# A change to a kernel

A Trainium2 kernel in Tile. Each change is traced through the code before it is run; then its result is given, and at the end why.

## The inputs

From the reference program:

~~~python
kernel_name = 'mk_decoder_postln_d2_seqx_r8_e5da28'
~~~

The reference program's inputs, by name, type and shape:

~~~text
x: float32 [4, 512, 128]
ctx_1024: float32 [4, 154, 128]
mask_BxS2_ik1: int32 [4, 154]
L0_attn_qkv_weight: float32 [384, 128]
L0_attn_qkv_weight_mask: float32 [384, 128]
L0_attn_out_weight: float32 [128, 128]
L0_attn_out_weight_mask: float32 [128, 128]
L0_attn_out_bias: float32 [128]
L0_attn_out_bias_mask: float32 [128]
L0_xattn_ln1_g: float32 [128]
L0_xattn_ln1_b: float32 [128]
L0_xattn_ln2_g: float32 [128]
L0_xattn_ln2_b: float32 [128]
L0_xattn_Wq: float32 [128, 1024]
L0_xattn_Wkv: float32 [128, 2048]
L0_xattn_Wo: float32 [1024, 128]
L0_ffn_router_w: float32 [16, 128]
L0_ffn_router_bias: float32 [16]
L0_ffn_up_proj: float32 [16, 128, 64]
L0_ffn_gate_proj: float32 [16, 128, 64]
L0_ffn_down_proj: float32 [16, 64, 128]
L0_ffn_sh_gate: float32 [128, 128]
L0_ffn_sh_up: float32 [128, 128]
L0_ffn_sh_down: float32 [128, 128]
L1_attn_Wq: float32 [128, 1024]
L1_attn_Wk: float32 [128, 1024]
L1_attn_Wv: float32 [128, 1024]
L1_attn_Wbeta: float32 [128, 16]
L1_attn_b_beta: float32 [16]
L1_attn_Wout: float32 [1024, 128]
L1_xattn_Wx: float32 [128, 128]
L1_xattn_bx: float32 [128]
L1_xattn_Wy: float32 [128, 128]
L1_xattn_by: float32 [128]
L1_xattn_Wv: float32 [128, 128]
L1_xattn_bv: float32 [128]
L1_ffn_Wr: float32 [8, 128]
L1_ffn_W1: float32 [8, 128, 512]
L1_ffn_b1: float32 [8, 512]
L1_ffn_Wo: float32 [512, 128]
L1_ffn_bo: float32 [128]
L1_ffn_gamma: float32 [128]
L1_ffn_beta: float32 [128]
~~~

## The kernel

This version passes the check below. Parts that the changes do not touch are left out, as marked.

~~~python
import itertools
import math
from contextlib import ExitStack
import concourse.bass as bass
import concourse.tile as tile
from concourse import mybir
from concourse._compat import with_exitstack
from concourse.masks import make_identity
F32 = mybir.dt.float32
F32R = mybir.dt.float32r
BF16 = mybir.dt.bfloat16
I32 = mybir.dt.int32
AF = mybir.ActivationFunctionType
ALU = mybir.AluOpType
AX = mybir.AxisListType
PSUM = bass.MemoryType.PSUM
P = 128
B = 4
T = 512
NT = T // P
S2 = 154
NC = B * S2
H = 16
KV = T + S2
KC = KV // 6
HC = S2 // 2
class _Skew:
    def __init__(self):
        self.now, self.due = 0, {}
    def later(self, steps, fn):
        self.due.setdefault(self.now + steps, []).append(fn)
    def step(self):
        self.now += 1
        for fn in self.due.pop(self.now, []):
            fn()
    def drain(self):
        while self.due:
            self.step()
@with_exitstack
def decoder_kernel(ctx: ExitStack, tc: tile.TileContext, a: dict, out: bass.AP):
    nc = tc.nc
    mm = nc.tensor.matmul
    const = ctx.enter_context(tc.tile_pool(name="const", bufs=1))
    res = ctx.enter_context(tc.tile_pool(name="res", bufs=1))
    small = ctx.enter_context(tc.tile_pool(name="small", bufs=4))
    def load(name, shape, src=None, pool=const, tag=None):
        t = pool.tile(shape, F32, tag=tag or name, name=name)
        nc.sync.dma_start(out=t, in_=a[name] if src is None else src)
        return t
    def load_row(name, n, pool=const):
        return load(name, [P, n], a[name].partition_broadcast(P), pool)
    def load_chunks(name, c, pool, tag=None):
        return load(name, [P, c, P], a[name].rearrange("(c p) d -> p c d", p=P), pool, tag)
    X = []
    for b in range(B):
        t = res.tile([P, NT, P], F32, tag=f"x{b}", name=f"x_in{b}")
        nc.sync.dma_start(
            out=t, in_=a["x"][b * T : (b + 1) * T, :].rearrange("(n p) d -> p n d", p=P)
        )
        X.append(t)
        if b == 0:
            s2_weights, s1_stack = ExitStack(), ExitStack()
            w2p = s2_weights.enter_context(tc.tile_pool(name="w2", bufs=1, side="right", reuse_waits="tile"))
# ... lines 64 to 71 stand in the diff
    nc.sync.dma_start(
        out=ctx_sb[:, 0:4, :], in_=a["ctx"][0 : 4 * P, :].rearrange("(n p) d -> p n d", p=P)
    )
    CR = NC - 4 * P
    nc.sync.dma_start(out=ctx_sb[0:CR, 4, :], in_=a["ctx"][4 * P : NC, :])
    ln1_g, ln1_b, ln2_g, ln2_b = (load(n, [P, 1]) for n in ("ln1_g", "ln1_b", "ln2_g", "ln2_b"))
    x_wq = load("x_wq", [P, 1024], pool=w2p)
    x_wk = load("x_wk", [P, 1024], a["x_wkv"][:, 0:1024], w2p)
    x_wv = load("x_wv", [P, 1024], a["x_wkv"][:, 1024:2048], w2p)
    x_wo = load_chunks("x_wo", 8, w2p)
    router_w = load("router_w", [P, 16], pool=w2p)
    router_b = load_row("router_b", 16, w2p)
    sh_gate = load("sh_gate", [P, P], pool=w2p)
    sh_up = load("sh_up", [P, P], pool=w2p)
    sh_down = load("sh_down", [P, P], pool=w2p)
    d_wb = load("d_wb", [P, H])
    d_bb = load_row("d_bb", H)
# ... lines 89 to 94 left out
    mhalf = const.tile([P, H], F32, tag="mhalf", name="mhalf")
    nc.gpsimd.memset(mhalf, -0.5)
    phalf = const.tile([P, H], F32, tag="phalf", name="phalf")
# ... lines 98 to 122 left out
    def norm_stats(src, n, eps, rows=P):
        st = small.tile([P, NT, 6], F32, tag="ln_st", name="ln_st")
        mv = small.tile([P, NT, 2], F32, tag="ln_mv", name="ln_mv")
# ... lines 126 to 129 left out
        ve = small.tile([P, NT], F32, tag="ln_ve", name="ln_ve")
        nc.gpsimd.tensor_scalar(ve[:rows, :n], mv[:rows, :n, 1], eps, None, ALU.add)
# ... lines 132 to 140 left out
    def layer_norm(dst, src, n, eps, rows=P):
        steps = norm_stats(src, n, eps, rows)
# ... lines 143 to 149 left out
        for _ in range(wait):
            yield
        apply(dst)
    def copy(dst, src):
        nc.sync.dma_start(out=dst.bitcast(I32), in_=src.bitcast(I32))
    def run(*gens):
        for g in gens:
            for _ in g:
                pass
    def transposed(psb, pool, x, k, bufs=None):
# ... lines 160 to 169 left out
    def split(pool, x, name, bufs=None, tag=None):
# ... lines 171 to 173 left out
        nc.vector.tensor_tensor(lo, x, hi, ALU.subtract)
# ... lines 175 to 177 left out
        mm(dst, ah, bh, start=True, stop=False)
        mm(dst, ah, bl, start=False, stop=False)
        mm(dst, al, bh, start=False, stop=True)
    s12 = ExitStack()
    w12 = s12.enter_context(tc.tile_pool(name="w12", bufs=1, side="right", reuse_waits="tile"))
    ctxT = const.tile([P, NC], F32, tag="ctxT", name="ctxT")
    ctxnT = w12.tile([P, NC], F32, tag="ctxnT", name="ctxnT")
    spare, ends, lns, kvs = [], [], {}, {}
    def bank(shape, name):
        return spare[0].tile(shape, F32, tag=spare[1], name=name)
    def step_ends():
        ends[:] = [x for x in ends if next(x, ends) is not ends]
    def context(dst):
        for k0, k1 in ((0, 4 * P), (4 * P, NC)):
# ... lines 192 to 201 left out
            else:
                nc.vector.tensor_scalar(dst[:, k0:k1], pc, ln1_g, ln1_b, ALU.mult, ALU.add)
# ... lines 204 to 207 left out
    def normed(b):
        ln = w12.tile([P, NT, P], F32, tag="ln", name=f"s2_ln{b}")
        lns[b] = ln
        yield from norm_steps(ln, X[b])
    def latents(b):
        ln = lns.pop(b)
        kv = w12.tile([P, KV], F32, tag="kv", name=f"s2_kv{b}")
# ... lines 215 to 219 left out
        nc.vector.tensor_scalar(
            kv[:, 0:T], pl.rearrange("p n t -> p (n t)"), ln2_g, ln2_b, ALU.mult, ALU.add
        )
        yield
        kvs[b] = split(w12, kv, f"s2kv{b}", tag="kv2")
        yield
    s23 = ExitStack()
# ... lines 227 to 236 stand in the diff
        def gated(dst, m, wt):
            nc.vector.scalar_tensor_tensor(dst, m, 0.0, wt, ALU.is_gt, ALU.mult)
        wg = s1_in.tile([P, 3 * P], F32, tag="wg", name="wg")
        sel = {}
        def select(g):
            for name, us in (("kh", (0, 2)), ("kl", (1,)), ("qh", (0, 1)), ("ql", (2,))):
                f = s1_in.tile([P, 4, 4, 8], F32, tag="self", name=f"self_{name}{g}", bufs=2)
# ... lines 244 to 246 left out
                        out=f[:, :, u, :], in_=f[:, :, u, :], pattern=[[-8, 4], [-1, 8]],
                        compare_op=ALU.not_equal, fill=1.0, base=-32 * g, channel_multiplier=1,
                    )
                t = s1_in.tile([P, P], F32R, tag=f"sel_{name}{g}", name=f"sel_{name}{g}")
                nc.scalar.copy(t, f.rearrange("p j u d -> p (j u d)"))
                sel[name, g] = t
        ones = s1_in.tile([P, 1], F32, tag="ones", name="ones")
# ... lines 254 to 266 stand in the diff
            for u in range(2):
                nc.gpsimd.affine_select(
                    out=r32[:, :, u], in_=r32[:, :, u], pattern=[[-32, 4]],
                    compare_op=ALU.not_equal, fill=1.0, base=-24 - u, channel_multiplier=1,
                )
# ... lines 272 to 289 stand in the diff
            px = bank([P, NT, P], f"s1_px{b}")
            for i in range(NT):
                nc.tensor.transpose(px[:, i, :], X[b][:, i, :], ident)
            yield
            xh = w.tile([P, T], F32R, tag="xh", name=f"s1_xh{b}")
            xl = w.tile([P, T], F32R, tag="xl", name=f"s1_xl{b}")
            nc.scalar.copy(xh, px.rearrange("p n t -> p (n t)"))
            yield
            nc.vector.tensor_tensor(xl, px.rearrange("p n t -> p (n t)"), xh, ALU.subtract)
            yield
            for i, n in enumerate("kq"):
# ... lines 301 to 309 left out
                nc.vector.scalar_tensor_tensor(l, pq, f, h, ALU.mult, ALU.subtract)
                qk[b, n] = h, l
                yield
            pv = bank([P, NT, P], f"s1_pv{b}")
            for i in range(NT):
                mm3(
                    pv[:, i, :], tuple(t[:, i * P : (i + 1) * P] for t in (xh, xl)),
# ... lines 317 to 327 stand in the diff
            for n, dst in (("k", Ks), ("q", Qs)):
                ps = bank([P, T], f"s1_s{n}{k}")
                mm(ps, sel[n + "h", g], qk[b, n][0], start=True, stop=False)
                mm(ps, sel[n + "l", g], qk[b, n][1], start=False, stop=True)
                yield
                t = w.tile([P, T], F32R, tag=f"{n}s", name=f"s1_{n}s{k}", bufs=3)
                if n == "k":
                    nc.scalar.activation(t, ps, AF.Identity, bias=ones)
                else:
                    nc.scalar.copy(t, ps)
                dst[k] = t
                yield
                yield
        def maxima():
# ... lines 342 to 353 stand in the diff
        def top(k, nm):
            mp = NM[k % 2]
            nc.vector.tensor_copy(mp[:, :, :, 24], nm)
# ... lines 357 to 363 stand in the diff
                    start=True, stop=True,
# ... lines 365 to 464 stand in the diff
                tt = slice(2 * i, 2 * i + 2)
                nc.vector.tensor_tensor(y[:, tt, :], pr, X[b][:, tt, :], ALU.add)
# ... lines 467 to 495 stand in the diff
            next(first)
        gated(wg, qkv_m, qkv_w)
        wg2 = split(s1_in, wg, "wg2")
        select(0)
        ones_rows()
        run(first, stack(0))
        gated(wo, out_m, out_w)
        gated(gb, out_bm, out_b)
        zeros(0)
        select(1)
        x_w2 = []
        for t, n in ((x_wq, "xq"), (x_wk, "xk"), (x_wv, "xv")):
            hi, lo = (
                w12.tile([P, 1024], F32R, tag=f"{n}_{i}", name=f"{n}_{i}") for i in "hl"
            )
            nc.scalar.copy(hi, t)
# ... lines 512 to 532 stand in the diff
            if k % 4 == 1 and k // 4 + 1 < B:
                steps.append(project(k // 4 + 1))
            elif k in (3, 10):
                steps.append(context(ctxT if k == 3 else ctxnT))
                steps.append(iter(range(6)))
            elif k == 11:
                steps.append(latents(0))
                steps.append(iter(range(9)))
            else:
                steps.append(iter(range(12)))
            if k == 6:
                ends.append(normed_context())
            if k == 8:
                ends.append(normed(0))
# ... lines 547 to 555 stand in the diff
            return tuple(
                w.tile([P, 2, n], F32R, tag=k, name=f"s2_{k}{p}") for k, n in (("KN", KV), ("QN", T))
            )
        kqn = [kq_tiles(0)]
        KA, QA = [], []
        for i in range(5):
# ... lines 562 to 565 left out
        VS, VL = [], []
        for i in range(2):
            t = w.tile([KC, 6, 2, 3, 64], F32R, tag=f"VS{i}", name=f"s2_VS{i}")
            nc.gpsimd.memset(t[:, :, :, 1, :].bitcast(F32), 1.0)
            VS.append(t)
# ... lines 571 to 575 left out
        spare[:] = psa, "a"
        def keys(p):
            b, m = p // 8, p % 8
            kv2 = kvs[b]
            cols = slice(m * P, (m + 1) * P)
            KN, QN = kqn.pop() if kqn else kq_tiles(p)
            for i in range(2):
                ks = slice(i * HK, min(KV, (i + 1) * HK))
# ... lines 584 to 588 left out
                nc.vector.tensor_tensor(KN[:, 1, ks], pk, KN[:, 0, ks], ALU.subtract)
                yield
            for u in range(2):
                r, ka = slice(64 * u, 64 * u + 64), KA[(2 * p + u) % 5]
# ... lines 593 to 604 left out
            nc.vector.scalar_tensor_tensor(
                QN[:, 1, :], pq, 0.125, QN[:, 0, :], ALU.mult, ALU.subtract
            )
            for u in range(2):
                r, qa = slice(64 * u, 64 * u + 64), QA[(2 * p + u) % 5]
# ... lines 610 to 618 left out
        def vals(p):
# ... lines 620 to 622 left out
            vc = slice(m * P, (m + 2) * P)
            for c2 in range(3):
                pv = bank([KC, 2, 4, 64], f"s2_pv{p}_{c2}")
                for i in range(2):
                    c = 2 * c2 + i
                    mm3(
                        pv[:, i].rearrange("p h d -> p (h d)"),
# ... lines 630 to 633 left out
                pvv = pv.rearrange("p i (r u) d -> p (i r) u d", u=2)
                cr = slice(4 * c2, 4 * c2 + 4)
                vh = VS[g].rearrange("p c r x d -> p (c r) x d")[:, cr, 0:3:2, :]
                nc.scalar.copy(vh, pvv)
                yield
                nc.vector.tensor_tensor(
                    VL[g].rearrange("p c r x d -> p (c r) x d")[:, cr, 0:3:2, :], pvv, vh, ALU.subtract
                )
                yield
        def maxima(p):
            m2 = small.tile([P, NT, 2, 2], F32, tag="m2", name=f"s2_m2{p}")
            for u in range(2):
                ka, qa = KA[(2 * p + u) % 5], QA[(2 * p + u) % 5]
                for qt in range(NT):
                    for i in range(2):
                        ks = slice(i * HK, min(KV, (i + 1) * HK))
                        at, tag = (psc, "c") if p == 0 and qt % 2 else (psm, "m")
                        sm = at.tile(
                            [P, ks.stop - ks.start], F32, tag=tag, name=f"s2_sm{p}_{u}{qt}{i}"
                        )
                        mm(
                            sm, qa[:, 0, qt * P : (qt + 1) * P], ka[:, 0, ks],
                            start=True, stop=True,
                        )
                        nc.vector.tensor_reduce(m2[:, qt, u, i : i + 1], sm, AX.X, ALU.max)
                        yield
            nm = small.tile([P, NT, 2], F32, tag="nm", name=f"s2_nm{p}")
            nc.vector.tensor_reduce(nm, m2, AX.X, ALU.max, negate=True)
            mb = small.tile([P, NT, 2, 2], BF16, tag="mb", name=f"s2_mb{p}")
            nc.vector.tensor_copy(mb[:, :, :, 0], nm)
            nc.vector.tensor_tensor(mb[:, :, :, 1], nm, mb[:, :, :, 0], ALU.subtract)
            yield
            yield
            pm = psm.tile([4, NT, P], F32, tag="m", name=f"s2_pm{p}")
            for qt in range(NT):
                mm(
                    pm[:, qt, :], mb[:, qt].rearrange("p u i -> p (u i)"), ident_b,
                    start=True, stop=True,
                )
            yield
            if p == 0:
# ... lines 675 to 681 stand in the diff
        late_e, late_h, late_l, acc = [], [], [], {}
        def weights(h, c2):
            n_ = f"{h}_{c2}"
            ka, qa = KA[h % 5], QA[h % 5]
            tag = ("x_wq", "x_wk", "x_wv")[(3 * h + c2) % 3]
            e = w2p.tile([KC, 2, T], F32, tag=tag, name=f"s2_e{n_}")
            for i in range(2):
                c = 2 * c2 + i
                ks = slice(c * KC, (c + 1) * KC)
                ps = psa.tile([KC, T], F32, tag="a", name=f"s2_st{n_}{i}")
                mm(ps, ka[:, 0, ks], qa[:, 0, :], start=True, stop=False)
                mm(ps, ka[0:66, 1, ks], qa[0:66, 1, :], start=False, stop=True)
                nc.scalar.activation(e[:, i, :], ps, AF.Exp)
                yield
            late_e.append((h, c2, e))
        def parts():
            h, c2, e = late_e.pop(0)
            el = w.tile([KC, 2, T], F32R, tag="el", name=f"s2_el{h}_{c2}", bufs=3)
            eh = w.tile([KC, 2, T], F32R, tag="eh", name=f"s2_eh{h}_{c2}", bufs=3)
            nc.scalar.copy(eh, e)
            nc.gpsimd.tensor_tensor(el, e, eh, ALU.subtract)
            late_h.append((h, c2, eh, 3 * h + c2))
            late_l.append((h, c2, el, 3 * h + c2))
        def operand(h):
            g, j = (h // 4) % 2, h % 4
            c0 = 64 * (j % 2)
            return tuple(
                t.rearrange("p c r x d -> p c r (x d)")[:, :, j // 2, c0 : c0 + P]
                for t in (VS[g], VL[g])
            )
        def values_h():
            h, c2, eh, _ = late_h.pop(0)
            if c2 == 0:
                acc[h] = psc.tile([P, T], F32, tag="c", name=f"s2_acc{h}")
            vs, vl = operand(h)
            for i in range(2):
                c = 2 * c2 + i
                mm(acc[h], vs[:, c], eh[:, i, :], start=(c == 0), stop=False)
                mm(acc[h], vl[:, c], eh[:, i, :], start=False, stop=False)
        def values_l():
            h, c2, el, _ = late_l.pop(0)
            vs, vl = operand(h)
            for i in range(2):
                c = 2 * c2 + i
                mm(acc[h], vs[:, c], el[:, i, :], start=False, stop=(c == 5))
            if c2 == 2:
                ends.append(finish(h))
        def finish(h):
            p = h // 2
            b, m = p // 8, p % 8
            lo, hi = slice(0, 64), slice(64, 128)
            if h % 2 == 0:
                outs[p] = w12.tile([P, T], F32, tag="oT", name=f"s2_oT{p}", bufs=4), w12.tile(
                    [P, T], F32, tag="rT", name=f"s2_rT{p}", bufs=2
                )
                r, s = lo, hi
            else:
                r, s = hi, lo
            a_ = acc.pop(h)
            o, rT = outs[p]
            nc.scalar.copy(rT[r], a_[s])
            yield
            nc.scalar.copy(o[r], a_[r])
            if h % 2 == 0:
                return
            for i in range(8):
                yield
                c = slice(i * 64, (i + 1) * 64)
                nc.vector.reciprocal(rT[:, c], rT[:, c])
            nc.gpsimd.tensor_tensor(o, o, rT, ALU.mult)
        def outcome(p):
            b, m = p // 8, p % 8
            if m == 1:
                ys[b] = w12.tile([P, NT, P], F32, tag="y", name=f"s2_y{b}")
            for i in range(2):
                pr = bank([P, 2, P], f"s2_pr{p}_{i}")
                for qt in range(2 * i, 2 * i + 2):
                    for j in range(2):
                        mm(
                            pr[:, qt % 2, :], outs[p - 1 + j][0][:, qt * P : (qt + 1) * P],
# ... lines 762 to 766 left out
                old = X[b][:, 2 * i : 2 * i + 2, :] if m == 1 else y
                nc.vector.tensor_tensor(y, pr, old, ALU.add)
                yield
            if m == 7:
                ends.append(norm_steps(X[b], ys[b]))
        def slot(s, tops, other, w_=None):
            next(other, None)
            if w_:
                next(w_)
            next(tops, None)
            if late_e:
                parts()
            if late_l and late_l[0][3] <= s - 3:
                values_l()
            next(tops, None)
            next(other, None)
            step_ends()
            if w_:
                next(w_)
                next(w_, None)
            next(tops, None)
            if late_h and late_h[0][3] <= s - 2:
                values_h()
            next(tops, None)
# ... lines 791 to 797 stand in the diff
                spare[:] = psa, "a"
                for _ in range(3):
                    next(steps)
                spare[:] = psb, "b"
                yield
            run(steps)
        def step_all():
            step_ends()
            return ends or None
        NP_ = 8 * B
        with tc.manual_schedule():
            run(keys(0))
            more = itertools.chain(keys(1), vals(0))
            for _ in maxima(0):
                next(more, None)
            run(more)
            ends.append(left_over(last))
            spare[:] = psb, "b"
            other = iter(range(2))
            for p in range(NP_ + 2):
                tops = maxima(p + 1) if p + 1 < NP_ else iter(())
                steps = [keys(p + 2) if p + 2 < NP_ else iter(range(9))]
                if p % 2 == 0:
                    steps.append(vals(p + 2) if p + 2 < NP_ else iter(range(9)))
                else:
                    b = p // 8 + 1
                    if p % 8 == 3 and b < B:
                        ends.append(normed(b))
                    if p % 8 == 5 and b < B:
                        steps.append(latents(b))
                    else:
                        steps.append(iter(range(3)))
                    steps.append(outcome(p - 2) if 2 < p < NP_ else iter(range(6)))
                other = itertools.chain(other, *steps)
                for k in range(6):
                    slot(6 * p + k, tops, other, weights(2 * p + k // 3, k % 3) if p < NP_ else None)
                run(tops)
    last = itertools.chain(other, outcome(NP_ - 1), iter(step_all, None))
    up_w = load("up_w", [P, 1024], pool=w2p, tag="x_wq")
    gate_w = load("gate_w", [P, 1024], pool=w2p, tag="x_wk")
    down_w = load_chunks("down_w", 8, w2p, tag="x_wv")
    s4_split, s4_right = ExitStack(), ExitStack()
    w4s = s4_split.enter_context(tc.tile_pool(name="w4s", bufs=1, reuse_waits="tile"))
    units = [(g, c) for g in range(2) for c in range(NT)]
    pre, delta, d4 = {}, {}, {}
    def own(kind, n, turns, shape, dtype=F32, k=""):
        i = n % turns
        early = i == 0 and kind != "qT" or i == 1 and kind in ("x", "kT")
        return d4["r" if early else "w"].tile(
            shape, dtype, tag=f"{kind}{k}{i}", name=f"s4_{kind}{n}_{k}", bufs=1
        )
    def rows(n, w, name, turns):
        dst = pre[n][name] = own(name, n, turns, [P, 8, 2, P])
        for m2 in range(4):
            pt = d4["bank"](f"s4_pt{n}", [P, 2, 2, P])
            for u in range(2):
                cols = slice((2 * m2 + u) * P, (2 * m2 + u + 1) * P)
# ... lines 855 to 857 left out
    def tokens4(n):
        g, c = units[n]
        px = d4["bank"](f"s4_px{n}", [P, 2, P])
        for i in range(2):
            nc.tensor.transpose(px[:, i, :], X[2 * g + i][:, c, :], ident)
# ... lines 863 to 866 left out
        nc.vector.tensor_tensor(lo, px, hi, ALU.subtract)
        pre[n] = {"x": (hi, lo)}
        yield 0
    def keys4(n):
# ... lines 871 to 873 left out
        u_["al"] = al = d4["d"].tile([2, H, 4, 32, 32], F32, tag="al", name=f"s4_ald{n}")
        u_["AD"] = AD = own("AD", n, 2, [P, 2, 2, 8, 64])
        pb = d4["bank"](f"s4_pb{n}", [P, 2, H])
# ... lines 877 to 901 left out
        sm = small.tile([P, 2, H], F32, tag="sm", name=f"s4_sm{n}", bufs=3)
# ... lines 903 to 947 left out
    def substitute(n, split):
        al = w2p.tile([P, 32, 32], F32, tag="x_wq", name=f"s4_al{n}")
        nc.sync.dma_start(out=al, in_=pre[n]["al"].rearrange("k h i s t -> (k h i) s t"))
        t = w2p.tile([P, 32, 32], F32, tag="x_wk", name=f"s4_t{n}")
# ... lines 952 to 955 left out
        for j in range(31):
            m = min(j + 1, split)
            for eng, e, c0, c1 in ((nc.gpsimd, "p", m, j + 1), (nc.vector, "v", 0, m)):
                if c0 == c1:
                    continue
                pr = d4["r"].tile([P, 256], F32, tag=f"pr{e}", name=f"s4_tp{n}_{j}{e}", bufs=1)
                pv = pr[:, 0 : (31 - j) * (c1 - c0)].rearrange("p (c i) -> p c i", c=c1 - c0)
# ... lines 963 to 972 left out
    with ExitStack() as st:
        w = st.enter_context(tc.tile_pool(name="s3_w", bufs=1, reuse_waits="tile"))
# ... lines 975 to 980 left out
        def bank3(shape, name):
            return psc.tile(shape, F32, tag="c", name=name)
# ... lines 983 to 1094 left out
        def outcome(b):
            hid = [hids.pop((b, c)) for c in range(9)]
            y = w.tile([P, NT, P], F32, tag="y", name=f"s3_y{b}")
            pr = psb.tile([P, NT, P], F32, tag="b", name=f"s3_pr{b}")
# ... lines 1099 to 1143 left out
        for _ in tokens(0):
# ... lines 1145 to 1156 left out
        for b in range(B):
            now[0] = b
            if b == 2:
# ... lines 1160 to 1162 left out
                d4["r"] = s4_right.enter_context(tc.tile_pool(name="s4_r", bufs=1, side="right", reuse_waits="tile"))
                d4["d"] = s4_right.enter_context(
                    tc.tile_pool(name="s4_d", bufs=2, space=bass.MemoryType.DRAM)
# ... lines 1166 to 1185 left out
        def at(tag, shape, name, dtype=F32, pool=None):
# ... lines 1187 to 1227 left out
        d5["some"] = some = small.tile([P, B], F32, tag="some", name="some", bufs=1)
# ... lines 1229 to 1241 left out
    def second_parts():
        def at(tag, shape, name, dtype=F32):
# ... lines 1244 to 1253 left out
        for i in range(2):
            pv = d4["bank"](f"s5_pv{i}", [HC, 4, P])
# ... lines 1256 to 1269 left out
    def attend(b):
        px = columns(b, "s5_px")
        yield
        xt, qT, sm, eT, y = (d5[n] for n in ("xt", "qT", "sm", "eT", "y"))
# ... lines 1274 to 1282 left out
        nm = small.tile([P, NT], F32, tag="nm5", name=f"s5_nm{b}")
# ... lines 1284 to 1317 left out
        nc.vector.tensor_scalar(tot, sums, d5["some"][:, b : b + 1], None, ALU.mult)
# ... lines 1319 to 1388 left out
    with ExitStack() as st:
        w = st.enter_context(tc.tile_pool(name="s4_w", bufs=2, reuse_waits="tile"))
        wk = st.enter_context(tc.tile_pool(name="s4", bufs=2, reuse_waits="tile"))
        psb = st.enter_context(tc.tile_pool(name="s4_b", bufs=8, space=PSUM, reuse_waits="tile"))
        def bank(name, shape=(P, 512)):
            return psb.tile(list(shape), F32, tag="b", name=name)
        d4["w"], d4["bank"] = w, lambda name, shape: bank(name, shape)
        for _ in tokens4(1):
# ... lines 1397 to 1410 left out
            t = w.tile([P, 8, P], F32, tag=f"WT{i}", name=f"s4_WT{i}", bufs=1) if i else w2p.tile([P, 8, P], F32, tag="x_wv", name=f"s4_WT{i}")
            nc.gpsimd.memset(t.rearrange("p h d -> p (h d)"), 0.0)
            WT.append(t)
        def place(n):
            td = pre[n]["td"]
            pre[n]["TT"] = TT = TTs[n % 2]
            for b in (0, 2, 1, 3):
                q, q1 = slice(32 * b, 32 * b + 32), slice(32 * (b % 2), 32 * (b % 2) + 32)
                nc.sync.dma_start(
                    out=TT[q, :, :, q1].rearrange("s k h t -> s (k h) t"),
                    in_=td[:, :, b].rearrange("k h s t -> s (k h) t"),
                )
        lo, hi = slice(0, 64), slice(64, 128)
        US = {}
        def solve(n, i):
# ... lines 1426 to 1443 left out
            def values(u):
                pv = bank(f"s4_pv{n}_{i}", [P, 4, 2, 64])
                mm3(
                    pv.rearrange("p m u d -> p (m u d)"), tuple(t[:, i, :] for t in x2),
                    tuple(t[:, 512 * u : 512 * u + 512] for t in delta["dv"]),
                )
                ms = slice(4 * u, 4 * u + 4)
                for p in range(2):
                    nc.vector.tensor_tensor(
                        z[p][:, ms, :], pv[:, :, p, :], bc_last(nk[:, p, ms], 64), ALU.mult
                    )
                return 648
# ... lines 1456 to 1503 left out
        def output(n, i):
# ... lines 1505 to 1508 left out
            oT = w2p.tile([P, 8, P], F32, tag="x_wo", name=f"s4_oT{n_}")
            for mh in range(2):
                ms = slice(4 * mh, 4 * mh + 4)
                ps = [bank(f"s4_ps{n_}_{mh}{p}", [P, 4, P]) for p in range(2)]
# ... lines 1513 to 1556 left out
            pr = bank(f"s4_pr{n_}", [P, P])
# ... lines 1558 to 1588 left out
        N = len(units)
# ... lines 1590 to 1614 left out
    with ExitStack() as st:
        w = st.enter_context(tc.tile_pool(name="s5_w", bufs=2, reuse_waits="tile"))
        psh = st.enter_context(tc.tile_pool(name="s5_h", bufs=1, space=PSUM, reuse_waits="tile"))
        psm = st.enter_context(tc.tile_pool(name="s5_m", bufs=2, space=PSUM, reuse_waits="tile"))
        psb = st.enter_context(tc.tile_pool(name="s5_b", bufs=2, space=PSUM, reuse_waits="tile"))
        rp = st.enter_context(tc.tile_pool(name="s5_raw", bufs=1, reuse_waits="tile"))
# ... lines 1621 to 1627 left out
        def bank(shape, name):
            return psb.tile(shape, F32, tag="b", name=name)
# ... lines 1630 to 1632 left out
        def experts(b, step):
# ... lines 1634 to 1636 left out
            def masked(e):
                pm = psm.tile([P, T], F32, tag="m", name=f"s6_pm{b}_{e}")
# ... lines 1639 to 1667 left out
        def outcome(b):
# ... lines 1669 to 1676 left out
            for i2 in range(2):
                ts = slice(2 * i2, 2 * i2 + 2)
                pr = bank([P, 2, P], f"s6_pr{b}_{i2}")
                for u in range(2):
                    i = 2 * i2 + u
                    for c in range(4):
                        mm(
                            pr[:, u, :], hid[c][:, i * P : (i + 1) * P], f_wo[:, c, :],
# ... lines 1685 to 1687 left out
                nc.vector.tensor_tensor(y[:, ts, :], pr, xb[:, ts, :], ALU.add)
                yield
            def stats(src, eps, k):
                st_ = small.tile([P, NT, 6], F32, tag="ln_st", name=f"s6_st{b}{k}")
                mv = small.tile([P, NT, 2], F32, tag="ln_mv", name=f"s6_mv{b}{k}")
# ... lines 1693 to 1696 left out
                ve = small.tile([P, NT], F32, tag="ln_ve", name=f"s6_ve{b}{k}")
                nc.gpsimd.tensor_scalar(ve, mv[:, :, 1], eps, None, ALU.add)
                rs = small.tile([P, NT], F32, tag="ln_rs", name=f"s6_rs{b}{k}")
# ... lines 1700 to 1703 left out
            for i in range(NT):
                nc.vector.scalar_tensor_tensor(
                    n1[:, i, :], y[:, i, :], mv[:, i, 0:1], f_g, ALU.subtract, ALU.mult
                )
            yield
            for i in range(NT):
                nc.vector.scalar_tensor_tensor(
                    y[:, i, :], n1[:, i, :], rs[:, i : i + 1], xg[:, i, :], ALU.mult, ALU.add
# ... lines 1712 to 1715 left out
            for i in range(NT):
                nc.vector.tensor_scalar(
                    x6[:, i, :], y[:, i, :], mv[:, i, 0:1], rs[:, i : i + 1],
                    ALU.subtract, ALU.mult,
# ... lines 1720 to 1730 left out
        def step():
            for g in list(gens):
                if next(g, gens) is gens:
                    gens.remove(g)
        for b in range(B):
            if b + 1 < B:
                gens.append(itertools.chain(attend(b + 1), route(b + 1, w)))
            experts(b, step)
            while gens:
                step()
            gens.append(outcome(b))
        run(*gens)
# ... lines 1743 to 1754 stand in the diff
        "x": i["x"].reshape(B * T, P),
        "ctx": i["ctx_1024"].reshape(NC, P),
# ... lines 1757 to 1764 stand in the diff
        "ln1_b": col(i["L0_xattn_ln1_b"]),
        "ln2_g": col(i["L0_xattn_ln2_g"]),
        "ln2_b": col(i["L0_xattn_ln2_b"]),
        "x_wq": i["L0_xattn_Wq"],
        "x_wkv": i["L0_xattn_Wkv"],
        "x_wo": i["L0_xattn_Wo"],
# ... lines 1771 to 1774 left out
        "down_w": i["L0_ffn_down_proj"].reshape(1024, P),
# ... lines 1776 to 1798 left out
def kernel(**inputs):
    import numpy as _np
    import concourse.bacc as _bacc
    from concourse.bass_utils import run_bass_kernel_spmd as _run
    nc = _bacc.Bacc("TRN2", target_bir_lowering=False, num_devices=1)
    arrays, aps = {}, {}
    for name, v in _layout({k: _np.asarray(v) for k, v in inputs.items()}).items():
        v = _np.ascontiguousarray(v)
        arrays[f"in_{name}_dram"] = v
        aps[name] = nc.dram_tensor(
            f"in_{name}_dram", v.shape, mybir.dt.from_np(v.dtype), kind="ExternalInput"
        ).ap()
    out = nc.dram_tensor("out_dram", (B * T, P), F32, kind="ExternalOutput").ap()
# ... lines 1812 to 1814 left out
    return r.results[0]["out_dram"].reshape(B, T, P)
~~~

## The check

Each version is built for the chip and then run in the instruction-level simulator with its race detector on. The run must end, and the outputs must be finite and agree with the reference within bounds. A version can fail by a data race, a semaphore race, a deadlock, NaN or inf, wrong values, a read of memory that it has not written, or a refusal by the build. The simulator fills memory that was never written with NaN and refuses most reads of bytes that still belong to an earlier tile. Tile gives a tile its slot at its first write; tiles of one tag take their slots in the order in which the code first writes them, while other ready work may be reordered; a deadlock over slots is found when the kernel is built. The race detector takes semaphore waits and drains, with what follows from them, as order. Queue order serves between TensorE's matmuls and transposes, except in the row-tile case below; on another engine it does not order a compute instruction's write after an earlier compute instruction's read, whatever the distance. It also counts as data races, when nothing orders them, two engines on one PSUM bank and 32-partition quadrant, reads included; two matmuls from different row tiles of one tiling mode into one bank and quadrant; and two Pool instructions in which different Q7 cores both read or both write the same 16 partitions, the cores being counted from each operand's start partition. A wait on an engine's compute instruction covers its earlier compute instructions. Most reads of SBUF or PSUM bytes last written under another tensor's name are refused, padding included.

## Change 1, to the kernel above

~~~diff
--- before.py
+++ after.py
@@ -64,8 +64,8 @@
             s1_in = s1_stack.enter_context(tc.tile_pool(name="s1_in", bufs=1, reuse_waits="tile"))
             qkv_w = load("qkv_w", [P, 3 * P], pool=s1_in)
             qkv_m = load("qkv_m", [P, 3 * P], pool=s1_in)
-    out_w = load("out_w", [P, 2, P], a["out_w"].rearrange("(c p) d -> p c d", p=P), s1_in)
-    out_m = load("out_m", [P, 2, P], a["out_m"].rearrange("(c p) d -> p c d", p=P), s1_in)
+    out_w = load("out_w", [P, 4, P], a["out_w"].rearrange("(c p) d -> p c d", p=P), s1_in)
+    out_m = load("out_m", [P, 4, P], a["out_m"].rearrange("(c p) d -> p c d", p=P), s1_in)
     out_b = load_row("out_b", P, pool=s1_in)
     out_bm = load_row("out_bm", P, pool=s1_in)
     ctx_sb = w2p.tile([P, 5, P], F32, tag="ctx", name="ctx_sb")
@@ -227,10 +227,10 @@
     s_dram = s12.enter_context(
         tc.tile_pool(name="s12_d", bufs=2, space=bass.MemoryType.DRAM)
     )
-    psa = s23.enter_context(tc.tile_pool(name="s1_a", bufs=3, space=PSUM, reuse_waits="tile"))
-    psm = s23.enter_context(tc.tile_pool(name="s1_m", bufs=2, space=PSUM, reuse_waits="tile"))
-    psb = s23.enter_context(tc.tile_pool(name="s1_b", bufs=1, space=PSUM, reuse_waits="tile"))
-    psc = s23.enter_context(tc.tile_pool(name="s1_c", bufs=2, space=PSUM, reuse_waits="tile"))
+    s1_psum = ExitStack()
+    psa = s1_psum.enter_context(tc.tile_pool(name="s1_a", bufs=3, space=PSUM, reuse_waits="tile"))
+    psm = s1_psum.enter_context(tc.tile_pool(name="s1_m", bufs=2, space=PSUM, reuse_waits="tile"))
+    psc = s1_psum.enter_context(tc.tile_pool(name="s1_c", bufs=1, space=PSUM, reuse_waits="tile"))
     with s1_stack as st:
         w = st.enter_context(tc.tile_pool(name="s1_w", bufs=1, reuse_waits="tile"))
         st.enter_context(tc.manual_schedule())
@@ -254,13 +254,11 @@
         NM = [
             s1_in.tile([P, NT, 4, 32], BF16, tag=f"NM{i}", name=f"s1_NM{i}") for i in range(2)
         ]
-        QM = [
-            [s1_in.tile([P, T], F32R, tag=f"QM{i}{j}", name=f"s1_QM{i}{j}") for j in range(4)]
-            for i in range(2)
+        VS = [
+            s1_in.tile([P, NT, H, 32], F32, tag=f"VS{i}", name=f"s1_VS{i}") for i in range(2)
         ]
-        VS = [
-            s1_in.tile([P, NT, 4, P], F32R, tag=f"VS{i}", name=f"s1_VS{i}") for i in range(2)
-        ]
+        for t in VS:
+            nc.gpsimd.memset(t.rearrange("p n h c -> p (n h c)"), 1.0)
         def ones_rows():
             r32 = s1_in.tile([P, 4, 2], F32, tag="r32", name="r32")
             nc.gpsimd.memset(r32.rearrange("p j u -> p (j u)"), 0.0)
@@ -272,18 +270,12 @@
             nc.vector.tensor_reduce(ones, r32.rearrange("p j u -> p (j u)"), AX.X, ALU.add)
         def zeros(i):
             nc.gpsimd.memset(NM[i].rearrange("p n j c -> p (n j c)"), 0.0)
-            for t in QM[i]:
-                nc.gpsimd.memset(t.bitcast(F32), 0.0)
-            t = VS[i]
-            nc.gpsimd.memset(t.rearrange("p n j c -> p (n j c)").bitcast(F32), 0.0)
-            for j in range(4):
-                nc.gpsimd.memset(t[:, :, j, 64 + 16 * j : 80 + 16 * j].bitcast(F32), 1.0)
-        wo = w12.tile([P, 2, P], F32, tag="wo", name="wo")
+        wo = w12.tile([P, 4, P], F32, tag="wo", name="wo")
         gb = s1_in.tile([P, P], F32, tag="gb", name="gb")
         scale = 1.0 / math.sqrt(P)
         units = [(b, g) for b in range(B) for g in range(4)]
         N = len(units)
-        qk, V, Qs, Ks, oT = ({} for _ in range(5))
+        qk, Qs, Ks, oT = ({} for _ in range(4))
         whole = set()
         spare[:] = psa, "a"
         def project(b):
@@ -317,11 +309,7 @@
                     tuple(t[:, 2 * P :] for t in wg2),
                 )
             yield
-            pvh = pv.rearrange("p n (h d) -> p n h d", d=8)
-            V[b] = w.tile([P, NT, H, 2, 8], F32R, tag="v", name=f"s1_v{b}", bufs=2)
-            nc.scalar.copy(V[b][:, :, :, 0, :], pvh)
-            yield
-            nc.vector.tensor_tensor(V[b][:, :, :, 1, :], pvh, V[b][:, :, :, 0, :], ALU.subtract)
+            nc.scalar.copy(VS[b % 2][:, :, :, 0:8], pv.rearrange("p n (h d) -> p n h d", d=8))
             yield
         def stack(k):
             b, g = units[k]
@@ -342,12 +330,17 @@
             for k in range(N):
                 nm = small.tile([P, NT, 4], F32, tag="nm", name=f"s1_nm{k}")
                 for qt in range(NT):
-                    for j in range(4):
-                        r = slice(32 * j, 32 * j + 32)
-                        sm = psm.tile([P, T], F32, tag="m", name=f"s1_sm{k}_{qt}_{j}")
-                        mm(sm, Qs[k][r, qt * P : (qt + 1) * P], Ks[k][r, :], start=True, stop=True)
+                    for jp in range(2):
+                        sm = psm.tile([P, 2, T], F32, tag="m", name=f"s1_sm{k}_{qt}_{jp}")
+                        for u in range(2):
+                            j = 2 * jp + u
+                            r = slice(32 * j, 32 * j + 32)
+                            mm(
+                                sm[:, u, :], Qs[k][r, qt * P : (qt + 1) * P], Ks[k][r, :],
+                                start=True, stop=True,
+                            )
                         nc.vector.tensor_reduce(
-                            nm[:, qt, j : j + 1], sm, AX.X, ALU.max, negate=True
+                            nm[:, qt, 2 * jp : 2 * jp + 2], sm, AX.X, ALU.max, negate=True
                         )
                         yield
                 ends.append(top(k, nm))
@@ -357,7 +350,7 @@
             nc.vector.tensor_tensor(mp[:, :, :, 25], nm, mp[:, :, :, 24], ALU.subtract)
             for _ in range(4):
                 yield
-            pm = psm.tile([P, NT, P], F32, tag="m", name=f"s1_pm{k}")
+            pm = bank([P, NT, P], f"s1_pm{k}")
             for qt in range(NT):
                 mm(
                     pm[:, qt, :], mp[:, qt].rearrange("p j c -> p (j c)"), ident_b,
@@ -365,100 +358,70 @@
                 )
             q = Qs[k]
             nc.vector.tensor_tensor(q, pm.rearrange("p n t -> p (n t)"), q.bitcast(F32), ALU.add)
-            for j in range(4):
-                r = slice(32 * j, 32 * j + 32)
-                copy(QM[k % 2][j][r, :], q[r, :])
-        def place(k, j):
-            b, g = units[k]
-            nc.vector.tensor_copy(
-                VS[k % 2][:, :, j, 16 * j : 16 * j + 16].rearrange("p n (u d) -> p n u d", u=2),
-                V[b][:, :, 4 * g + j],
-            )
-        late_e, late_h, late_l, acc = [], [], [], {}
+        es, acc = {}, {}
         def weights(s):
             k, kt, jp = s // 8, s % 8 // 2, s % 2
-            e = w2p.tile([P, 2, T], F32, tag=("x_wq", "x_wk", "x_wv")[s % 3], name=f"s1_e{s}")
+            e = w.tile([P, 2, T], F32, tag="e", name=f"s1_e{s}", bufs=6)
+            ps = [psa.tile([P, T], F32, tag="a", name=f"s1_st{s}_{u}") for u in range(2)]
             for u in range(2):
-                ps = psa.tile([P, T], F32, tag="a", name=f"s1_st{s}_{u}")
+                r = slice(64 * jp + 32 * u, 64 * jp + 32 * u + 32)
+                mm(ps[u], Ks[k][r, kt * P : (kt + 1) * P], Qs[k][r, :], start=True, stop=True)
+            for u in range(2):
+                nc.scalar.activation(e[:, u, :], ps[u], AF.Exp)
+            es[s] = e
+        def values(s):
+            k, kt = s // 8, s % 8 // 2
+            b, g = units[k]
+            if kt == 0:
+                acc[k] = psc.tile([P, T], F32, tag="c", name=f"s1_acc{k}")
+            e = [es.pop(s), es.pop(s + 1)]
+            for j in range(4):
                 mm(
-                    ps, Ks[k][:, kt * P : (kt + 1) * P], QM[k % 2][2 * jp + u],
-                    start=True, stop=True,
-                )
-                nc.scalar.activation(e[:, u, :], ps, AF.Exp)
-                yield
-            late_e.append((s, e))
-        def parts():
-            s, e = late_e.pop(0)
-            el = w.tile([P, 2, T], F32R, tag="el", name=f"s1_el{s}", bufs=4)
-            eh = w.tile([P, 2, T], F32R, tag="eh", name=f"s1_eh{s}", bufs=3)
-            free = s >= 8 * N - 16
-            if s % 8 in (7,) or free and s % 2:
-                nc.vector.tensor_copy(eh, e)
+                    acc[k][32 * j : 32 * j + 32, :], VS[b % 2][:, kt, 4 * g + j, :],
+                    e[j // 2][:, j % 2, :], start=(kt == 0), stop=(kt == 3),
+                )
+            if kt == 3:
+                finish(k)
+        def finish(k):
+            b, g = units[k]
+            if g == 0 and b % 2 == 0:
+                o = w.tile([P, T], F32, tag="oT", name=f"s1_oT{b}_{g}")
             else:
-                nc.scalar.copy(eh, e)
-            if s % 8 in (2, 6) and not free or free and s % 2 == 0:
-                ends.append(low_part(el, e, eh))
-            else:
-                nc.gpsimd.tensor_tensor(el, e, eh, ALU.subtract)
-            late_h.append((s, eh))
-            late_l.append((s, el))
-        def low_part(el, e, eh):
-            yield
-            nc.vector.tensor_tensor(el, e, eh, ALU.subtract)
-        def values(s, e, low):
-            k, kt, jp = s // 8, s % 8 // 2, s % 2
-            if s % 8 == 0 and not low:
-                acc[k] = psc.tile([P, T], F32, tag="c", name=f"s1_acc{k}")
-            for u in range(2):
-                j = 2 * jp + u
-                mm(
-                    acc[k], VS[k % 2][:, kt, j, :], e[:, u, :],
-                    start=(s % 8 == 0 and u == 0 and not low), stop=(s % 8 == 7 and u == 1 and low),
-                )
-            if s % 8 == 7 and low:
-                ends.append(finish(k))
-        def finish(k, acc=acc):
+                o = w12.tile([P, T], F32, tag="oT", name=f"s1_oT{b}_{g}", bufs=4)
+            nc.scalar.copy(o, acc.pop(k))
+            oT[b, g] = o
+            ends.append(scaled(k, o))
+        def scaled(k, o):
             b, g = units[k]
-            t, gg = g // 2, slice(64 * (g % 2), 64 * (g % 2) + 64)
-            if g % 2 == 0:
-                oT[b, t] = w12.tile([P, T], F32, tag="oT", name=f"s1_oT{b}_{t}", bufs=4), w12.tile(
-                    [P, T], F32, tag="rT", name=f"s1_rT{b}_{t}", bufs=2
-                )
-            a_ = acc.pop(k)
-            o, rT = oT[b, t]
-            nc.scalar.copy(rT[gg], a_[64:128])
-            yield
-            nc.scalar.copy(o[gg], a_[0:64])
             if g == 2:
                 nc.gpsimd.tensor_tensor(X[b], X[b], bc_mid(gb, NT), ALU.add)
-            if g % 2 == 0:
-                return
-            sd = s_dram.tile([8, T], F32, tag="sd", name=f"s1_sd{b}_{t}")
-            nc.sync.dma_start(out=sd, in_=rT[0:P:16, :])
-            rc = small.tile([P, 32], F32, tag="rc", name=f"s1_rc{b}_{t}", bufs=1)
-            nc.sync.dma_start(out=rc, in_=sd.rearrange("h (c e) -> (h c) e", c=16))
+            sd = s_dram.tile([4, T], F32, tag="sd", name=f"s1_sd{k}")
+            nc.sync.dma_start(out=sd, in_=o[8:P:32, :])
+            rc = small.tile([P, 16], F32, tag="rc", name=f"s1_rc{k}", bufs=2)
+            nc.sync.dma_start(out=rc, in_=sd.rearrange("h (c e) -> (h c) e", c=32))
             for _ in range(9):
                 yield
             nc.vector.reciprocal(rc, rc)
-            rd = s_dram.tile([8, T], F32, tag="rd", name=f"s1_rd{b}_{t}")
-            nc.sync.dma_start(out=rd.rearrange("h (c e) -> (h c) e", c=16), in_=rc)
-            for h in range(8):
+            rd = s_dram.tile([4, T], F32, tag="rd", name=f"s1_rd{k}")
+            nc.sync.dma_start(out=rd.rearrange("h (c e) -> (h c) e", c=32), in_=rc)
+            rT = w12.tile([P, T], F32, tag="rT", name=f"s1_rT{k}", bufs=2)
+            for j in range(4):
                 nc.sync.dma_start(
-                    out=rT[16 * h : 16 * h + 16, :], in_=rd[h].partition_broadcast(16)
+                    out=rT[32 * j : 32 * j + 32, :], in_=rd[j].partition_broadcast(32)
                 )
             for _ in range(8):
                 yield
             nc.gpsimd.tensor_tensor(o, o, rT, ALU.mult)
-            whole.add((b, t))
+            whole.add((b, g))
         def outcome(b):
             y = w12.tile([P, NT, P], F32, tag="y", name=f"s1_y{b}")
             for i in range(2):
                 pr = bank([P, 2, P], f"s1_pr{b}_{i}")
                 for qt in range(2 * i, 2 * i + 2):
-                    for t in range(2):
+                    for g in range(4):
                         mm(
-                            pr[:, qt % 2, :], oT[b, t][0][:, qt * P : (qt + 1) * P], wo[:, t, :],
-                            start=(t == 0), stop=(t == 1),
+                            pr[:, qt % 2, :], oT[b, g][:, qt * P : (qt + 1) * P], wo[:, g, :],
+                            start=(g == 0), stop=(g == 3),
                         )
                 yield
                 yield
@@ -467,29 +430,16 @@
                 yield
             ends.append(norm_steps(X[b], y))
         def slot(s, tops, other):
-            w_ = weights(s) if s < 8 * N else None
             next(other, None)
-            if w_:
-                next(w_)
-            if late_e:
-                parts()
-            if late_l and late_l[0][0] <= s - 4:
-                values(*late_l.pop(0), True)
+            if s < 8 * N:
+                weights(s)
+            next(other, None)
             next(tops, None)
+            step_ends()
+            if s % 2 and s >= 3:
+                values(s - 3)
             next(other, None)
-            if s < 8 * N + 3:
-                step_ends()
-            if w_:
-                next(w_)
-                next(w_, None)
-            if late_h and late_h[0][0] <= s - 2:
-                values(*late_h.pop(0), False)
-            next(tops, None)
-            if s < 8 * N + 3:
-                step_ends()
-            if s % 8 >= 4 and s // 8 + 1 < N:
-                place(s // 8 + 1, s % 4)
-            next(other, None)
+            step_ends()
         tops = maxima()
         first = project(0)
         for _ in range(3):
@@ -512,21 +462,16 @@
             nc.gpsimd.tensor_tensor(lo, t, hi, ALU.subtract)
             x_w2.append((hi, lo))
         wq2, wk2, wv2 = x_w2
-        for i in range(16):
+        for i in range(8):
             next(tops)
-            if i == 9:
+            if i == 4:
                 run(stack(1))
         zeros(1)
         select(2)
-        for i in range(10):
+        for i in range(5):
             next(tops)
             step_ends()
-            if i < 8 and i % 2 == 0:
-                place(0, i // 2)
-        for i in range((10 + 1) // 2, 4):
-            place(0, i)
         select(3)
-        spare[:] = psb, "b"
         other = iter(range(2))
         for k in range(N + 1):
             steps = [stack(k + 2) if k + 2 < N else iter(range(6))]
@@ -547,9 +492,15 @@
             steps.append(outcome(k // 4 - 1) if k % 4 == 1 and k > 4 else iter(range(6)))
             other = itertools.chain(other, *steps)
             for i in range(8):
-                if 8 * k + i < 8 * N + 5:
+                if 8 * k + i < 8 * N + 3:
                     slot(8 * k + i, tops, other)
+        run(other)
     last = outcome(B - 1)
+    s1_psum.close()
+    psa = s23.enter_context(tc.tile_pool(name="s2_a", bufs=3, space=PSUM, reuse_waits="tile"))
+    psm = s23.enter_context(tc.tile_pool(name="s2_m", bufs=2, space=PSUM, reuse_waits="tile"))
+    psb = s23.enter_context(tc.tile_pool(name="s2_b", bufs=1, space=PSUM, reuse_waits="tile"))
+    psc = s23.enter_context(tc.tile_pool(name="s2_c", bufs=2, space=PSUM, reuse_waits="tile"))
     with ExitStack() as st:
         w = st.enter_context(tc.tile_pool(name="s2_w", bufs=1, reuse_waits="tile"))
         def kq_tiles(p):
@@ -675,7 +626,7 @@
                 nc.vector.tensor_copy(
                     QA[0][64:66, 1, :], pm[0:2].rearrange("p n t -> p (n t)")
                 )
-            mr = w.tile([4, T], F32R, tag="mr", name=f"s2_mr{p}", bufs=2)
+            mr = w.tile([4, T], F32R, tag="mr", name=f"s2_mr{p}")
             nc.vector.tensor_copy(mr, pm.rearrange("p n t -> p (n t)"))
             for u in range(p == 0, 2):
                 copy(QA[(2 * p + u) % 5][64:66, 1, :], mr[2 * u : 2 * u + 2, :])
@@ -791,7 +742,7 @@
             step_ends()
             next(other, None)
         def left_over(steps):
-            while (B - 1, 1) not in whole:
+            while (B - 1, 3) not in whole:
                 yield
             yield
             for _ in range(2):
@@ -1743,12 +1694,14 @@
     s4_right.close()
     s2_weights.close()
 def _layout(i):
+    import numpy as _np
     def experts(w):
         return w.transpose(1, 0, 2).reshape(w.shape[1], -1)
     def row(v):
         return v.reshape(-1)
-    def twice(w):
-        return w.reshape(H, 8, P)[:, [0, 1, 2, 3, 4, 5, 6, 7] * 2].reshape(2 * P, P)
+    def apart(w):
+        w = w.reshape(H, 8, P)
+        return _np.concatenate([w, _np.zeros((H, 24, P), w.dtype)], 1).reshape(4 * P, P)
     def col(v):
         return v.reshape(-1, 1)
     return {
@@ -1757,8 +1710,8 @@
         "mask": row(i["mask_BxS2_ik1"]),
         "qkv_w": i["L0_attn_qkv_weight"].T,
         "qkv_m": i["L0_attn_qkv_weight_mask"].T,
-        "out_w": twice(i["L0_attn_out_weight"].T),
-        "out_m": twice(i["L0_attn_out_weight_mask"].T),
+        "out_w": apart(i["L0_attn_out_weight"].T),
+        "out_m": apart(i["L0_attn_out_weight_mask"].T),
         "out_b": row(i["L0_attn_out_bias"]),
         "out_bm": row(i["L0_attn_out_bias_mask"]),
         "ln1_g": col(i["L0_xattn_ln1_g"]),
~~~

### Trace

1. Hunks in order.
 - `out_w`/`out_m` become `[P, 4, P]`.
 - The stage 1 PSUM pools move to `s1_psum`: `psa` 3, `psm` 2, `psc` 1, no `psb`.
 - `QM` goes; `VS` becomes `[P, NT, H, 32]` F32, memset to 1.0. `wo` grows.
 - `project` writes `VS[b % 2]`.
 - `maxima` makes `[P, 2, T]` tiles; `pm` comes from `bank`.
 - `weights`, `values`, `finish` and `scaled` are rewritten: `e` bufs 6, tag `oT` (w12 bufs 4), `rT`, `sd`/`rd`, `rc`.
 - `outcome` sums four groups. `slot` and the loop are shortened, and `run(other)` is added.
 - New stage 2 PSUM pools are opened. `mr` loses `bufs=2`. `left_over` waits for `(B - 1, 3)`. `_layout` uses `apart`.

2. PSUM space. `[P, T]` F32 is 2 KiB, one bank; `[P, 2, T]` is two banks. Three `a`, two double `m` and one `c` give 3 + 4 + 1 = 8 banks. Stage 2 has 3 + 2 + 1 + 2 = 8 after `s1_psum.close()`. Both fit.

3. Do row tiles collide? In `maxima`, `u=0` and `u=1` write `sm[:, 0, :]` and `sm[:, 1, :]`, separate banks. In `weights` each `ps[u]` is its own bank, and a reused bank waits for its `Exp` to have read it. No two row tiles meet in one bank.

4. `values` writes `acc[k][32j:32j+32, :]` four times into one bank with `start=(kt == 0)`. The Trainium skill (PSUM) states that the clear covers the bank times the written quadrants, so each j clears only its own quadrant. The stationary operand is `[128, 32]`, and the output start gives the column tile. Legal.

5. Values. `VS` columns 0:8 hold V and columns 8:32 hold 1.0, so row 32j+8 of `acc` is the exponential sum. `o[8:P:32, :]` takes partitions 8, 40, 72, 104, giving `[4, T]`. `rc` views 4 × 32 rows of 16, which is 128 × 16. `apart` places head 4g+j at row 128g+32j with 24 zero rows, matching `wo[:, g, :]`. The extra rows of `o` are finite. The arithmetic agrees.

6. Is `VS[0]` overwritten too soon? `project(2)` runs at k=5, from about slot 42 on. Unit 3's last `values(30)` is issued in slot 33. For `VS[1]`, unit 7 ends in slot 65 and `project(3)` starts in k=9, slot 72 or later. Safe.

7. Does `outcome(b)` read before the multiply? `finish(3)` runs in slot 33. `scaled` yields 9 + 8 = 17 times, so its 18th call issues the multiply. One call falls at the end of slot 33 and two in each later slot, so it lands in slot 42. `outcome(0)` follows five chains of about 24 calls plus stack and project, near call 138, which is slot 46. The order holds. Similarly, unit 11 multiplies in slot 106 and `outcome(2)` starts near slot 109.

8. Slots of w12 tag `oT`, 4 of them. The g=0 tiles of b=0 and b=2 go to `w`. The w12 order is: (0,1),(0,2),(0,3),(1,0..3),(2,1..3),(3,0..3). (1,1) is first written in slot 49, and `outcome(0)` issues its last matmuls by about slot 47. (3,1) is first written in slot 113, and `outcome(2)` finishes reading near slot 110. Within stage 1 each reuse has its release issued earlier.

9. Across the stage boundary: (3,0), (3,1), (3,2) and (3,3) then fill all four slots. They are read only by `last = outcome(B - 1)`, which stage 2 runs through `left_over`. Stage 2 allocates from the same tag: `outs[p] = w12.tile([P, T], F32, tag="oT", ..., bufs=4)`. Is `outs[0]` first written before `outcome(3)` has been issued?

10. Progress of `scaled(15)`. `values(126)` is called in slot 129, and the closing `step_ends()` is its call 1. Slot 130 makes calls 2 and 3, and the loop ends at `8 * N + 3 = 131`. `run(other)` does not step `ends`. In stage 2 the printed `slot` has two `step_ends()`: slot 0 gives 4, 5; slot 1 gives 6, 7; slot 2 gives 8, 9; slot 3 gives 10, 11; slot 4 gives 12, 13; slot 5 gives 14, 15; slot 6 gives 16, 17; slot 7 gives 18. So `whole.add((3, 3))` happens in slot 7. `left_over` then yields, and starts `outcome(3)` at the end of slot 7, with the second half in slot 8. The printed code before slot 0, `run(keys(0))` and `maxima(0)` with `run(more)`, shows no stepping of `ends`.

11. Progress of stage 2's `finish(0)`. `parts` gives each late entry the key 3h+c2. `values_l` runs when `late_l[0][3] <= s - 3`: key 0 in slot 3, key 1 in slot 4, key 2 in slot 5. Key 2 has `c2 == 2`, so `ends.append(finish(h))` occurs in slot 5 before the middle `step_ends()`. That call issues `nc.scalar.copy(rT[r], a_[s])`; the second one in slot 5 issues `nc.scalar.copy(o[r], a_[r])`, the first write of `outs[0]`.

12. So the first write of the fifth `oT` tile stands in slot 5, and the last reads of all four earlier tiles stand in slots 7 and 8. Can later work overtake? The block is under `tc.manual_schedule()`. On the machine, ScalarE is strict FIFO according to the Trainium skill (PSUM). A copy waiting there holds back the `Exp` of following slots. TensorE's score matmuls then run out of the three `a` banks ahead of the `outcome(3)` matmuls in its queue. Those matmuls are what would free a slot: a cycle.

13. Was this closed before the change? The old code had one `oT` per pair of groups: b=3 held two tiles, leaving two of four slots for `outs[0]` and `outs[1]`. The change doubles the tiles but keeps `bufs=4`; sending g=0 to `w` covers only even b, and b=3 is odd.

14. Does `rT`, with two slots, do the same? `scaled(14)` starts in slot 121 and multiplies in slot 130, so `s1_rT14` is free when `s2_rT0` is written. `s1_rT15` is first written at call 10, stage 2 slot 3. This one closes.

15. `psa` also serves `bank` now. `px` may be held over three chain calls while `weights` takes two banks, which makes three. `pm` in `step_ends` comes after the `Exp`s have been issued and can use a freed slot. No hold of four appears. The full SBUF total cannot be formed from the printed lines.

16. The calculation and bank layout hold. The fault is step 12: four live `oT` tiles at the boundary while a fifth is demanded two slots before they can be read. It depends on counted program order rather than timing. The forecast is a deadlock over slots when the kernel is built; left-out stage 2 lines are the remaining uncertainty.

Verdict before the run: it deadlocks (chance of passing: 20 in 100).

### Result

The version deadlocked.

~~~text
DeadlockException: Deadlock detected!
Tile s2_oT0_3308 (needed by I-3320, InstTensorCopy from kernel.py::695) is waiting for a slot of tag 'oT' of pool 'w12' (bufs=4); all of that tag's slots are held by s1_oT3_0_2553, s1_oT3_1_2711, s1_oT3_2_2821, s1_oT3_3_2896.
Tile s2_pk3_0_3364 (needed by I-3365, InstMatmult from kernel.py::178) is waiting for a slot of tag 'b' of pool 's2_b' (bufs=1); all of that tag's slots are held by s2_pv2_2_3321.
If the tiles on a line above must be live at the same time, raise bufs= for their tag or give some of them another tag.
  line 1765, in kernel: with tile.TileContext(nc, schedule_with_timeline_sim=True) as tc:
~~~

## Trying a fix

Steps 9 to 12 found it: `s2_oT0` asks for a fifth `oT` slot of `w12` while `s1_oT3_0` to `s1_oT3_3` hold all four. The `s2_pk3_0` line, waiting for `s2_pv2_2`, is likely a consequence. `outcome(3)` must come before slot 5, so `scaled(15)` must be stepped during `maxima(0)`.

~~~diff
--- before.py
+++ after.py
@@ -762,4 +762,5 @@
             for _ in maxima(0):
                 next(more, None)
+                step_ends()
             run(more)
             ends.append(left_over(last))
~~~

`scaled(15)` needs 15 more calls; `maxima(0)` yields at least 19 times. `left_over` then issues the halves of `outcome(3)` in slots 0 and 1, before `finish(0)` asks for `oT` in slot 5. No tile or bank is added, and `rT` keeps two slots. `outcome(3)` borrows one `a` bank at a time and ends with it inside the same call. Left-out lines and a race or space fault hidden behind the deadlock remain the risk; the count favours a pass. Chance of passing: 73 in 100.

The patched version passed the check.

The run confirms that stepping `ends` during `maxima(0)` cures the deadlock; the patched version was not run on a chip. In "so `scaled(15)` must be stepped during `maxima(0)`" the "must" is false: calls before that loop, or a fifth `oT` slot if SBUF has room, would also break this wait. All of change 1 stays. Given up is the later place of `scaled(15)`, and with it of `outcome(3)`, among the slots; the order still rests on counted yields.

## Why change 1 failed

The deciding rule comes from the check's text: a tile takes its slot at its first write, in code order. A write that waits for a slot deadlocks when the last readers of the old tiles depend on work that stands behind it. Here the copy into `s2_oT0` (I-3320) stands on ScalarE ahead of the copy that reads `s2_pv2_2`, whose matmuls begin at I-3322. The matmul into `s2_pk3_0` waits for that bank, and by the count of slots the matmuls of `outcome(3)` follow it on TensorE. The second line of the message is thus the other half of the cycle. Before change 1 the same late `outcome(B - 1)` was harmless, because a pair of groups shared one tile and two of the four slots were free.

On a chip. The build stops while the instructions are being ordered, so no program exists and nothing reaches a chip.

The trace in hindsight. The forecast was right, by the real cause: steps 10 and 11 decided it, and slots 5, 7 and 8 recount correctly.

Step 12 is false in "run out of the three `a` banks": the message names tag `b` of `s2_b`, with one slot. Step 7 is false in "near call 138, which is slot 46": at three calls a slot, call 138 is the last of slot 45. The multiply in slot 42 still comes first. Step 9 is too strong in "read only by": `scaled` reads each tile as well, and in the failing version `scaled(15)` multiplies the tile of (3, 3) in stage 2 slot 7. The matmuls of `outcome(3)` are still the last readers.

Steps 6 to 8 lean on the left-out length of `project`. Step 15 leaves the SBUF total open; the patched version, which adds no tile, passed. The claim in step 10 that nothing printed steps `ends` before slot 0 fits that result, since such calls are all that the patch adds.

To carry over. When a change raises the number of tiles of one tag that stay live across a stage boundary, count them against `bufs`, and check that the last reader of the oldest is issued before the write that needs its slot, or that nothing this reader waits for, on its own queue or through another tag, stands behind that write.
